# A change to a kernel

A Trainium2 kernel in raw Bass. Each change is traced through the code before it is run; then its result is given, and at the end why.

## The inputs

From the reference program:

~~~python
kernel_name = 'mk_seq_postln_d1_jaxref_r4_957358'
_drawn_inputs = setup_inputs
def setup_inputs(seed: int=0):
    np.random.seed(seed)
    _w = jnp.asarray
    def _L0_attn_setup():
        import jax, jax.numpy as jnp
        import numpy as np
        N_HEAD = 16
        def _rope_cos_sin(T, D):
            half = D // 2
            i = jnp.arange(half, dtype=jnp.float32)
            alpha = 1.0 / 10000.0 ** (2.0 * i / D)
            ang = jnp.arange(T, dtype=jnp.float32)[:, None] * alpha
            return (jnp.cos(ang), jnp.sin(ang))
        def _apply_rope(t, cos, sin):
            half = t.shape[-1] // 2
            xr, xi = (t[..., :half], t[..., half:])
            return jnp.concatenate([xr * cos - xi * sin, xr * sin + xi * cos], axis=-1)
        key = jax.random.key(seed)
        ks = jax.random.split(key, 5)
        B, T, C = (4, 512, 256)
        s = 0.02
        x = jax.random.normal(ks[0], (B, T, C), jnp.float32)
        wq = jax.random.normal(ks[1], (C, C), jnp.float32) * s
        wk = jax.random.normal(ks[2], (C, C), jnp.float32) * s
        wv = jax.random.normal(ks[3], (C, C), jnp.float32) * s
        wp = jax.random.normal(ks[4], (C, C), jnp.float32) * s
        zb = jnp.zeros((C,), jnp.float32)
        return {'x': x, 'wq': wq, 'bq': zb, 'wk': wk, 'bk': zb, 'wv': wv, 'bv': zb, 'wp': wp, 'bp': zb}
    _L0_attn_in = _L0_attn_setup()
    def _L0_ffn_setup():
        import jax, jax.numpy as jnp
        import numpy as np
        TOP_K = 8
        NUM_EXPERTS = 32
        HIDDEN = 256
        EXPERT_DIM = 128
        key = jax.random.key(seed)
        k1, k2, k3, k4 = jax.random.split(key, 4)
        hidden_states = jax.random.normal(k1, (1, 512, HIDDEN), dtype=jnp.float32)
        gate_w = jax.random.normal(k2, (NUM_EXPERTS, HIDDEN), dtype=jnp.float32) * 0.02
        gate_up_w = jax.random.normal(k3, (NUM_EXPERTS, 2 * EXPERT_DIM, HIDDEN), dtype=jnp.float32) * 0.02
        down_w = jax.random.normal(k4, (NUM_EXPERTS, HIDDEN, EXPERT_DIM), dtype=jnp.float32) * 0.02
        return {'hidden_states': hidden_states, 'gate_w': gate_w, 'gate_up_w': gate_up_w, 'down_w': down_w}
    _L0_ffn_in = _L0_ffn_setup()
    _d = {'L0_attn_x': _L0_attn_in['x'], 'L0_attn_wq': _L0_attn_in['wq'], 'L0_attn_bq': _L0_attn_in['bq'], 'L0_attn_wk': _L0_attn_in['wk'], 'L0_attn_bk': _L0_attn_in['bk'], 'L0_attn_wv': _L0_attn_in['wv'], 'L0_attn_bv': _L0_attn_in['bv'], 'L0_attn_wp': _L0_attn_in['wp'], 'L0_attn_bp': _L0_attn_in['bp'], 'L0_ffn_gate_w': _L0_ffn_in['gate_w'], 'L0_ffn_gate_up_w': _L0_ffn_in['gate_up_w'], 'L0_ffn_down_w': _L0_ffn_in['down_w']}
    _x0 = _d['L0_attn_x']
    _d['L0_attn_x'] = jax.random.normal(jax.random.fold_in(jax.random.key(seed), 1), (16, 512, 256), dtype=_x0.dtype)
    del _x0
    return _d
def setup_inputs(seed=0):
    import zlib
    import numpy as np
    out = dict(_drawn_inputs(seed))
    spreads = {'L0_attn_bq': (0.0, 0.8),
     'L0_attn_bk': (0.0, 0.8),
     'L0_attn_bv': (0.0, 0.1),
     'L0_attn_bp': (0.0, 0.1)}
    factors = {'L0_attn_wq': 8.0,
     'L0_attn_wk': 8.0,
     'L0_attn_wv': 4.666,
     'L0_ffn_gate_w': 8.0,
     'L0_ffn_gate_up_w': 8.0,
     'L0_ffn_down_w': 8.0}
    for name, (base, spread) in spreads.items():
        noise = np.random.default_rng([zlib.crc32(name.encode()), seed]).standard_normal(out[name].shape)
        drawn = base * np.exp(spread * noise) if base else spread * noise
        out[name] = jnp.asarray(drawn.astype(out[name].dtype))
    for name, factor in factors.items():
        out[name] = (out[name] * factor).astype(out[name].dtype)
    return out
~~~

## The kernel

This version passes the check below. Parts that the changes do not touch are left out, as marked.

~~~python
from contextlib import ExitStack
import numpy as np
import concourse.bass as bass
import concourse.mybir as mybir
F32 = mybir.dt.float32
# ... lines 6 to 11 stand in the diff
P = 128
B, T, C = 16, 512, 256
H, D = 16, 16
E, F, TOPK = 32, 128, 8
NT = T // P
NC = C // P
# ... lines 18 to 23 left out
DV = D + 1
# ... lines 25 to 60 left out
SLOT_SPLIT = 26
SLOT_LOWER = 29
# ... lines 63 to 70 left out
SCATTER_STEPS = 20
SLOT_WEIGHTS = 31
# ... lines 73 to 75 left out
STEPS = 32
LE = STEPS // NQ
PLACES = [(4, 0), (5, 1), (6, 0), (6, 2), (7, 0), (7, 1), (7, 2), (0, 1), (1, 0), (1, 1), (1, 2)]
MSLOT = {at: m for m, at in enumerate(PLACES)}
MHALF = 4
# ... lines 81 to 93 stand in the diff
SLOT0 = [sum(NSLOT[:g]) for g in range(NG + 1)]
# ... lines 95 to 108 stand in the diff
for _ in range(NG):
    TB.append(TB[-1] + 48)
# ... lines 111 to 124 stand in the diff
NXR = 20
def split_slots():
# ... lines 127 to 130 left out
SINGLES = split_slots()
def pieces(n):
    return 2 if SINGLES[n // 2] else 1
def table_columns():
    columns, seen = [], [[0, 0] for _ in range(NG)]
    for n in range(2 * S):
        g = [k for k in range(NG) if SLOT0[k] <= n // 2 < SLOT0[k + 1]][0]
        kind = int(SINGLES[n // 2])
        columns.append([TAB0[g] + kind * NPAIR[g] + seen[g][kind] + b for b in range(pieces(n))])
        seen[g][kind] += pieces(n)
# ... lines 141 to 147 stand in the diff
    return max(k for k in range(end) if k % NYR == r)
def uses_before(n):
    return [k for k in range(n) if HOMES[k] == HOMES[n]]
def loaded(n):
    return 16 * sum(pieces(k) for k in uses_before(n) + [n])
GROUP_OF = [g for g in range(NG) for _ in range(NSLOT[g])]
def batch_group(b):
    return [g for g, (lo, hi) in enumerate(GROUPS) if lo <= b < hi][0]
def table_of(i):
    return [g for g, (lo, hi) in enumerate(GROUPS) if hi == i]
# ... lines 158 to 164 stand in the diff
def prep_step(i, e):
    if e % LE != PREP_K:
# ... lines 167 to 171 left out
def odd_plan():
    bank, at = {}, [0]
# ... lines 174 to 189 left out
    for i in range(B + 2):
        for e in range(STEPS):
# ... lines 192 to 219 left out
            if prep_step(i, e):
# ... lines 221 to 224 left out
                if stage == 1 and p in (2, 3):
                    take(i, "fin", p - 2)
    return bank
ODD_BANK = odd_plan()
# ... lines 229 to 241 stand in the diff
        def sem(name):
            return ctx.enter_context(nc.semaphore(name))
# ... lines 244 to 246 left out
        wqT = sb("wqT", [P, NC, C])
        wkT = sb("wkT", [P, NC, C])
        wvT = sb("wvT", [P, NC, C])
        wpT = sb("wpT", [P, NC, C])
        gateT = sb("gateT", [P, NC, E])
        cosT = sb("cosT", [P, T])
        sinT = sb("sinT", [P, T])
# ... lines 254 to 261 left out
        before = sb("before", [P, P], BF16)
# ... lines 263 to 267 left out
        sm, ve, rs, rinv, rc = tiny[:, 20:24], tiny[:, 24:28], tiny[:, 28:32], tiny[:, 32:34], tiny[:, 34:36]
        nb = tiny[:, 36:40]
# ... lines 270 to 277 stand in the diff
        vx = sb("vx", [P, 2 * VW])
        pT = [sb("pT0", [P, 4, T]), sb("pT1", [P, 4, T - P])]
        work = sb("work", [P, 3 * T])
        xin = sb("xin", [P, NT, C])
        xTden = sb("xTden", [P, NC, T])
# ... lines 283 to 286 left out
        yev = sb("yev", [P, T])
        mn = sb("mn", [P, NT, 4])
        mr = sb("mr", [P, NT, 4])
        mp = sb("mp", [P, NT, 3, 4], BF16)
        mrow = sb("mrow", [12, T], BF16)
# ... lines 292 to 298 stand in the diff
        lg2 = sb("lg2", [P, NT, E])
# ... lines 300 to 313 stand in the diff
        ztab = sb("ztab", [1, NG, E], I32)
        spare = sb("spare", [P, RW])
        biasp = spare[:, :].bitcast(BF16)[:, 0:C]
# ... lines 317 to 322 stand in the diff
        mm = prep[:, 3 * C:3 * C + E]
        mgu = prep[:, 3 * C + E:3 * C + 3 * E].rearrange("p (e m) -> p e m", e=E)
# ... lines 325 to 329 left out
        def flat(v):
            return v.rearrange("p a t -> p (a t)")
        row_homes = [(qs.rearrange("p r h t -> p (r h t)"), 5), (ks.rearrange("p r h t -> p (r h t)"), 5),
                     (flat(pT[1][:, :, :]), 2), (pbuf[:, :, :, :].rearrange("p r a t -> p (r a t)"), 2),
                     (flat(xTden[:, :, :]), 1), (flat(ynum[:, :, :]), 1), (flat(qf[:, :, :]), 1), (flat(x1[:, :, :]), 1),
                     (flat(xin[:, :, :]), 1), (spare[:, :], 1)]
        def row_views(dt, width):
            return [home.bitcast(dt)[:, k * 2 * width:(k + 1) * 2 * width].rearrange("p (m c) -> p m c", m=2)
                    for home, count in row_homes for k in range(count)]
# ... lines 339 to 353 stand in the diff
        ps = ctx.enter_context(nc.psum_tensor("ps", [P, 8, 512], F32))
        BANK_G, BANK_U, BANK_PV, BANK_X = (0, 1), (2, 3), 7, (4, 5)
        s_cst = sem("s_cst")
        s_wnat = sem("s_wnat")
        s_row = [sem("s_row0"), sem("s_row1")]
        s_drow = [sem("s_drow0"), sem("s_drow1")]
        s_set = sem("s_set"); s_id = sem("s_id"); s_ones = sem("s_ones")
        s_wT = sem("s_wT"); s_wev = sem("s_wev")
        s_sv = sem("s_sv"); s_mid = sem("s_mid")
        s_scl = sem("s_scl"); s_str = sem("s_str"); s_shi = sem("s_shi"); s_slo = sem("s_slo")
        s_mm = sem("s_mm"); s_dtr = sem("s_dtr"); s_dev = sem("s_dev"); s_dm = sem("s_dm")
        s_fin = sem("s_fin"); s_rb = sem("s_rb"); s_rcb = sem("s_rcb")
        s_dsc = sem("s_dsc"); s_dhi = sem("s_dhi"); s_dlo = sem("s_dlo")
        s_xin = sem("s_xin"); s_p1t = sem("s_p1t"); s_xT = sem("s_xT")
        s_p1q = sem("s_p1q"); s_rope = sem("s_rope"); s_pp = sem("s_pp"); s_rot = sem("s_rot"); s_part = sem("s_part"); s_rest = sem("s_rest"); s_spl2 = sem("s_spl2"); s_qkw = sem("s_qkw")
        s_p1v = sem("s_p1v"); s_vx = sem("s_vx")
        s_stk = [sem(f"s_stk{k}") for k in range(3)]
        s_mx = sem("s_mx"); s_red = sem("s_red"); s_spl = sem("s_spl")
        s_mt = sem("s_mt"); s_mr = sem("s_mr")
        s_md = [sem(f"s_md{k}") for k in range(3)]
        s_st = sem("s_st"); s_exp = sem("s_exp"); s_pv = sem("s_pv"); s_yv = sem("s_yv")
        s_yw = sem("s_yw"); s_yd = sem("s_yd"); s_dn = sem("s_dn"); s_rw = sem("s_rw")
        s_xr = sem("s_xr"); s_yn = sem("s_yn"); s_yr = sem("s_yr"); s_prj = sem("s_prj")
        s_ln1 = sem("s_ln1"); s_rs1 = sem("s_rs1"); s_nb = sem("s_nb"); s_bmm = sem("s_bmm"); s_bias = sem("s_bias"); s_x1 = sem("s_x1"); s_x1s = sem("s_x1s")
        s_x1t = sem("s_x1t"); s_x1T = sem("s_x1T"); s_gt = sem("s_gt"); s_ve = sem("s_ve")
        s_rt = sem("s_rt"); s_le = sem("s_le"); s_rank = sem("s_rank"); s_val = sem("s_val"); s_idx = sem("s_idx"); s_w8 = sem("s_w8")
        s_scat = sem("s_scat"); s_tail = sem("s_tail")
        s_tcomp = sem("s_tcomp"); s_ttr = sem("s_ttr"); s_tab = sem("s_tab")
        s_hi = sem("s_hi"); s_lo = sem("s_lo")
        s_xs = [sem(f"s_xs{k}") for k in range(NXR)]
        s_xt = sem("s_xt"); s_xe = sem("s_xe")
        s_g = sem("s_g"); s_u = sem("s_u"); s_d = sem("s_d")
# ... lines 386 to 398 stand in the diff
        def parts(b, n):
            return first_parts if (b, n) == (0, 1) else pbuf[:, :, :, :]
# ... lines 401 to 404 left out
        def wait(eng, s, value):
            if value > 0:
                eng.wait_ge(s, value)
        def has(i, lo, hi):
            return lo <= i <= hi
# ... lines 410 to 422 left out
        def along(v, n):
            return v.rearrange("p (m o) -> p m o", o=1).to_broadcast([P, v.shape[1], n])
# ... lines 425 to 429 left out
        class Table:
            def __init__(self, eng, row, top):
                self.eng, self.row, self.top = eng, row, top
                self.regs = [[eng.alloc_register(f"block_{row}_{kind}_{k}") for k in range(NREG)] for kind in range(2)]
                self.values = {}
            def load(self, c):
                g = [k for k in range(NG) if TAB0[k] <= c < TAB0[k + 1]][0]
                kind = int(c >= TAB0[g] + NPAIR[g])
                first, total = TAB0[g] + kind * NPAIR[g], (NPAIR[g], NSINGLE)[kind]
                j = (c - first) // NREG * NREG
                count = min(NREG, total - j)
                if j == 0:
                    wait(self.eng, s_tab, g + 1)
                self.eng.load(self.regs[kind][0:count], tab[self.row:self.row + 1, first + j:first + j + count])
                for k in range(count):
                    self.values[first + j + k] = self.eng.snap(self.regs[kind][k], min_val=0, max_val=self.top[g])
            def __call__(self, n, b):
                c = COLUMNS[n][b]
                if c not in self.values:
                    self.load(c)
                return self.values[c]
        block = ctx.enter_context(nc.Block())
        @block.sync
        def _(sp):
            def constants():
                for dst, src in ((cosT[:, :], cos_t), (sinT[:, :], sin_t)):
                    sp.dma_start(dst, src).then_inc(s_cst, 16)
                for dst, src in ((bqc, bq), (bkc, bk)):
                    for r in range(2):
                        sp.dma_start(dst[:, r:r + 1], src.rearrange("(h r j o) -> r h j o", h=H, r=2, o=1)[r]).then_inc(s_cst, 16)
# ... lines 460 to 462 left out
                sp.dma_start(x1[:, 0, 0:P], mask_h[0]).then_inc(s_cst, 16)
                sp.dma_start(x1[:, 1, 0:P], mask_h[1]).then_inc(s_cst, 16)
                sp.dma_start(route[:, :], route_h).then_inc(s_cst, 16)
            sp.dma_start(ident[:, :], ident_h).then_inc(s_id, 16)
# ... lines 467 to 473 left out
            constants()
            for e in range(2):
# ... lines 476 to 482 stand in the diff
                    wait(sp, s_qkw, 192 * (b + 1))
                wait(sp, s_st, NU * (m - 2))
                for n, dst in enumerate((qs, ks)):
                    sp.dma_start(dst[0:KS, r, :, :],
# ... lines 487 to 515 left out
            def write_parts(b, n):
                runs = (((0, 3, 0), (3, 2, 0), (5, 1, 0)), ((0, 3, 0), (3, 2, 1), (5, 1, 2)))[n]
                wait(sp, s_pp, 2 * b + n + 1)
                dst = parts_dram[b, n].rearrange("(p r a) t -> r p a t", r=2, a=6)
                for half in range(2):
                    for at, count, part in runs:
                        src = parts(b, n)[:, half, part:part + count, :] if n == 0 else \
# ... lines 523 to 529 stand in the diff
                    wait(sp, s_tab, g + 1)
                if e % NREG == 0:
# ... lines 532 to 538 stand in the diff
                g = GROUP_OF[n // 2]
                if n == 2 * SLOT0[g]:
                    wait(sp, s_scat, 512 * GROUPS[g][1])
                    wait(sp, s_tail, 16 * (NG + E * (g + 1)))
# ... lines 543 to 546 left out
                if n == LATER:
                    wait(sp, s_x1s, 16 * NB)
                    wait(sp, s_x1t, 2 * NB)
                    wait(sp, s_lo, NB)
                    wait(sp, s_prj, 2 * NB)
# ... lines 552 to 572 stand in the diff
                    wait(sp, s_x1s, 16 * NB)
                    wait(sp, s_rcb, 1)
                    wait(sp, s_dlo, E // 2)
                wait(sp, s_cmb, 7 * (q - 2) + 5)
                sp.dma_start(x1r[:, q % 2, :], x1_dram[b, t * P:(t + 1) * P, :]).then_inc(s_x1r[q % 2], 16)
            def rows_out(q):
                b, t = q // NT, q % NT
                wait(sp, s_nrm, q + 1)
                sp.dma_start(out[b, t * P:(t + 1) * P, :], fin[q % (2 * NT)]).then_inc(s_os[q % (2 * NT)], 16)
# ... lines 582 to 602 left out
            for i in range(NB):
                nxt = has(i, 0, NB - 2)
                for e in range(STEPS):
# ... lines 606 to 613 left out
                    if i > 0:
                        end_of_batch(i, e)
# ... lines 616 to 622 stand in the diff
                tails(i, e)
# ... lines 624 to 635 stand in the diff
                        sum_rows(q + 2)
            for q in range((B - 1) * NT - 1, B * NT):
                rows_out(q)
            for r in range(2 * NT):
                sp.wait_ge(s_os[r], 16 * B * NT // (2 * NT))
        @block.gpsimd
        def _(pool):
# ... lines 643 to 645 left out
            def rsqrt(b):
                wait(pool, s_ln1, LN * b + LN)
                nc.gpsimd.tensor_scalar(ve[:, :], mv[:, :, 1], 1.0, EPS, ALU.mult, ALU.add).then_inc(s_ve, 1)
                wait(pool, s_ve, b + 1)
                nc.gpsimd.tensor_tensor(rs[:, :], ve[:, :], mhalf[:, :], ALU.pow).then_inc(s_rs1, 1)
# ... lines 651 to 653 left out
            def scatter(b, j):
                g, t, k = batch_group(b), j // TOPK, j % TOPK
                if j == 0:
                    wait(pool, s_idx, b + 1)
                    wait(pool, s_lo, b + 1)
                    wait(pool, s_w8, WT * (b + 1))
                at = idx[:, b, t * TOPK + k:t * TOPK + k + 1]
                pool.indirect_dma_start(xsort[g][:, :], bass.IndirectOffsetOnAxis(ap=at, axis=0),
# ... lines 662 to 688 stand in the diff
                wait(pool, s_nrm, NT * (b - 1))
                nc.gpsimd.tensor_tensor(lrs[:, half * NT:(half + 1) * NT], lve[:, half * NT:(half + 1) * NT], mhalf[:, :],
                                        ALU.pow).then_inc(s_rs2, 1)
# ... lines 692 to 694 left out
            pool.wait_ge(s_ones, 1)
# ... lines 696 to 702 stand in the diff
                if e == SLOT_RSQRT and has(i, 1, NB):
                    rsqrt(i - 1)
                if e == SLOT_STORE and has(i, 1, NB):
                    store_x1(i - 1)
# ... lines 707 to 719 stand in the diff
            class Odd:
# ... lines 721 to 734 left out
            for n, m in enumerate((0, 1)):
                xpose4(n, lambda k: x1T[:, m, (k % 2) * C + (k // 2) * P:(k % 2) * C + (k // 2) * P + P]).then_inc(s_wT, 1)
# ... lines 737 to 875 left out
            expert = Table(pe, 0, [E - 1] * NG)
# ... lines 877 to 890 left out
            def gate_or_up(s, m):
# ... lines 892 to 900 left out
                for a in range(2):
                    n = 2 * s + a
                    r, width = n % NXT, BLK // pieces(n)
                    if m == 0:
                        wait(pe, s_xe, n + 1)
                    for b in range(pieces(n)):
                        e, rows = expert(n, b), slice(b * width, (b + 1) * width)
# ... lines 908 to 1013 left out
        def _(act):
            def actv(o, i, f, **k):
                return nc.scalar.activation(o, i, f, **k)
# ... lines 1017 to 1079 left out
            def values(b, v):
# ... lines 1081 to 1083 left out
                dst = vx[:, at:at + 2 * H * DV].rearrange("p (m h d) -> p m h d", m=2, h=H)
# ... lines 1085 to 1101 left out
            def upper_rows(b):
                wait(act, s_x1, NT * (b + 1))
                wait(act, s_scat, 512 * b)
                actv(xhl[:, :, 0:C], x1[:, :, :], ACT.Copy).then_inc(s_hi, 1)
            def attention_out(i, g):
# ... lines 1107 to 1109 left out
                actv(yev[:, :], ps[:, BANK_PV, :], ACT.Copy).then_inc(s_yv, 1)
            def attention_store(i, g):
                wait(act, s_yv, NQ * i + g + 1)
                act.dma_start(att_dram[i, 4 * g:4 * g + 4].rearrange("h w d t -> (h w d) t"), yev[:, :]).then_inc(s_yw, 16)
            expert = Table(act, 0, [E - 1] * NG)
            def block_copy(n):
# ... lines 1116 to 1121 left out
                actv(xT[:, n % NXT, :, :].rearrange("p k t -> p (k t)"), ps[:, BANK_X[n % 2], :].bitcast(F16), ACT.Copy).then_inc(s_xe, 1)
            def tanh(s):
                wait(act, s_g, s + 1)
                wait(act, s_h, s - 1)
                width = BLK // pieces(2 * s)
                for a in range(2):
                    for b in range(pieces(2 * s)):
# ... lines 1129 to 1134 stand in the diff
                actv(hh[:, s % 2, :], hf[:, s % 2, :], ACT.Copy).then_inc(s_hh, 1)
            def rows_copy(n):
# ... lines 1137 to 1141 left out
                else:
                    wait(act, s_ys[n % NYR], stored(n - NYR))
                for m in range(2):
                    actv(ysb[n % NYR][:, m, :], ps[:, y_bank(n), m * C:(m + 1) * C], ACT.Copy,
                         scale=xw[HOMES[n]][:, m, bass.ds(expert(n, m % pieces(n)), 1)]).then_inc(s_yc[n % NYR], 1)
# ... lines 1147 to 1192 left out
            for k in range(S + LAG):
# ... lines 1194 to 1205 left out
                    x1_out(i - 1, SLOT_X1_OUT.index(e))
                if k < S:
# ... lines 1208 to 1215 stand in the diff
        def _(dve):
            V = nc.vector
            dve.wait_ge(s_id, 16)
            dve.wait_ge(s_cst, N_CST)
            V.tensor_copy(identb[:, :], ident[:, :]).then_inc(s_set, 1)
            V.tensor_copy(identh[:, :], ident[:, :]).then_inc(s_set, 1)
            V.tensor_copy(maskq[:, :], x1[:, 0, 0:P]).then_inc(s_set, 1)
            V.tensor_copy(maskk[:, :], x1[:, 1, 0:P]).then_inc(s_set, 1)
            V.tensor_scalar(before[:, :], x1[:, 0, 0:P], 0.0, None, ALU.is_lt).then_inc(s_set, 1)
            V.memset(ones[:, :], 1.0).then_inc(s_set, 1)
            V.memset(mhalf[:, :], -0.5).then_inc(s_set, 1)
# ... lines 1227 to 1232 stand in the diff
            def measure(stage, e):
                if stage == 0:
                    r = e % 2
                    dve.wait_ge(s_row[r], 16 * (e // 2 + 1))
                    V.tensor_reduce(mx2[:, r, :], rows_gu(r), axis=AX.X, op=ALU.max,
# ... lines 1238 to 1261 left out
                    V.tensor_reduce(rinv[:, :], ps[:, odd_bank("fin", 0), 0:C].rearrange("p (m f) -> p m f", m=NC), axis=AX.X,
                                    op=ALU.max).then_inc(s_mid, 1)
# ... lines 1264 to 1312 left out
            def reduce_unit(at, m):
# ... lines 1314 to 1316 left out
                V.tensor_reduce(mn[:, tt, h0:h0 + nh],
                                ps[:, odd_bank("max", at, m), 0:nh * n].rearrange("p (a n) -> p a n", a=nh),
                                axis=AX.X, op=ALU.max, negate=True).then_inc(s_red, 1)
# ... lines 1320 to 1343 left out
            def router_mask(b):
# ... lines 1345 to 1348 left out
                V.tensor_tensor(lg[:, :, :], lg[:, :, :], along(v8[:, :, 0], E), ALU.subtract).then_inc(s_rt, 1)
            def rank_in(b):
                wait(dve, s_rank, b + 1)
                wait(dve, s_tcomp, TB[len([1 for lo, hi in GROUPS if hi <= b])])
                at = VT * b
                k = ps[:, odd_bank("rank", b), 0:(NT + 1) * E].rearrange("p (t e) -> p t e", t=NT + 1)
                V.tensor_tensor(val[:, :, :], k[:, 0:NT, :], under(base[:, :], NT), ALU.add).then_inc(s_val, 1)
                wait(dve, s_val, at + 1)
                V.tensor_tensor(val[:, :, :], val[:, :, :], msk, ALU.mult).then_inc(s_val, 1)
                V.tensor_tensor(base[:, :], base[:, :], k[:, NT, :], ALU.add).then_inc(s_val, 1)
# ... lines 1359 to 1362 left out
                V.tensor_scalar(idx[:, b, :], pos8[:, :, :].rearrange("p t k -> p (t k)"), -1.0, None,
                                ALU.add).then_inc(s_idx, 1)
            def router_weights(b):
                n = [WT * b]
                def step(ins):
                    n[0] += 1
                    ins.then_inc(s_w8, 1)
                    wait(dve, s_w8, n[0])
                wait(dve, s_le, b + 1)
                step(V.tensor_tensor(le[:, :, :], le[:, :, :], msk, ALU.mult))
                step(V.tensor_reduce(sm[:, :], le[:, :, :], axis=AX.X, op=ALU.add))
# ... lines 1374 to 1379 stand in the diff
                    n[0] += 1
                    ins.then_inc(s_tcomp, 1)
                    wait(dve, s_tcomp, n[0])
                def running(src):
                    step(V.tensor_copy(cum[0][:, 16:], src))
                    for k in range(5):
                        at, to = cum[k % 2], cum[1 - k % 2]
# ... lines 1387 to 1396 left out
                if part == 0:
                    b = GROUPS[g][1] - 1
                    wait(dve, s_val, VT * (b + 1))
                    wait(dve, s_w8, WT * (b + 1))
# ... lines 1401 to 1445 left out
            def ln_stats(b, v):
                tiles = range(2 * v, 2 * v + 2)
# ... lines 1448 to 1458 left out
            def lower_rows(b):
                wait(dve, s_hi, b + 1)
                V.tensor_tensor(xhl[:, :, C:2 * C], x1[:, :, :], xhl[:, :, 0:C], ALU.subtract).then_inc(s_lo, 1)
            def gated(s):
                wait(dve, s_th, tanhs(s))
                V.scalar_tensor_tensor(out=hf[:, s % 2, :], in0=hf[:, s % 2, :], scalar=1.0, in1=ps[:, BANK_G[s % 2], :],
                                       op0=ALU.add, op1=ALU.mult).then_inc(s_t1, 1)
# ... lines 1466 to 1474 left out
            expert = Table(dve, 0, [E - 1] * NG)
            def rows_copy(n):
# ... lines 1477 to 1481 left out
                else:
                    wait(dve, s_ys[n % NYR], stored(n - NYR))
                for m in range(2):
                    V.tensor_scalar(ysb[n % NYR][:, m, :], ps[:, y_bank(n), m * C:(m + 1) * C],
                                    xw[HOMES[n]][:, m, bass.ds(expert(n, m % pieces(n)), 1)], None, ALU.mult).then_inc(s_yc[n % NYR], 1)
# ... lines 1487 to 1495 stand in the diff
                wait(dve, s_cmb, at + 2)
                wait(dve, s_os[q % (2 * NT)], 16 * (q // (2 * NT)))
                V.tensor_tensor(a, rows[:, 0, :], rows[:, 1, :], ALU.add).then_inc(s_cmb, 1)
                wait(dve, s_cmb, at + 3)
                V.tensor_tensor(a, a, rcb[:, :], ALU.mult).then_inc(s_cmb, 1)
                wait(dve, s_cmb, at + 4)
                wait(dve, s_x1r[r], 16 * (q // 2 + 1))
                V.tensor_tensor(a, a, x1r[:, r, :], ALU.add).then_inc(s_cmb, 1)
                wait(dve, s_cmb, at + 5)
                V.bn_stats(st2, a).then_inc(s_cmb, 1)
                wait(dve, s_cmb, at + 6)
                V.bn_aggr(lmv[:, q % (2 * NT), :], st2).then_inc(s_cmb, 1)
                if q % NT == NT - 1:
                    half = q // NT % 2
                    wait(dve, s_cmb, at + 7)
                    wait(dve, s_rs2, q // NT)
                    V.tensor_scalar(lve[:, half * NT:(half + 1) * NT], lmv[:, half * NT:(half + 1) * NT, 1], EPS, None,
                                    ALU.add).then_inc(s_ve2, 1)
# ... lines 1514 to 1569 left out
            V.tensor_tensor(bias[:, :], bias[:, :], ps[:, BANK_PV, 0:C], ALU.add).then_inc(s_bias, 1)
# ... lines 1571 to 1577 left out
            def end_of_batch(i, e):
# ... lines 1579 to 1585 left out
                if e == SLOT_MEAN:
# ... lines 1587 to 1597 stand in the diff
                    for t in table_of(i - 1):
                        block_table(t, e - SLOT_TABLE)
            for i in range(NB):
                for e in range(STEPS):
# ... lines 1602 to 1622 left out
            for k in range(NK):
# ... lines 1624 to 1632 left out
                if 0 <= k - LAG < S:
                    rows_copy(2 * (k - LAG) + 1)
                for q in TILES_AT.get(k, ()):
                    total(q)
                    if q >= NT:
                        last_norm(q - NT)
# ... lines 1639 to 1644 stand in the diff
                last_norm(q)
def tables():
    i = np.arange(HALF, dtype=np.float32)
    alpha = (np.float32(1.0) / np.power(np.float32(10000.0), np.float32(2.0) * i / np.float32(D))).astype(np.float32)
    ang = np.arange(T, dtype=np.float32)[:, None] * alpha
    rows = np.tile(ang.T, (H, 1))
    cos_t, sin_t = np.cos(rows).astype(np.float32), np.sin(rows).astype(np.float32)
# ... lines 1652 to 1662 stand in the diff
    import concourse.bacc as _bacc
    from concourse.bass_utils import run_bass_kernel_spmd as _run
    nc = _bacc.Bacc("TRN2", target_bir_lowering=False, num_devices=1, dynamic_dma_scratch_size=8192)
    arrays = {name: np.ascontiguousarray(inputs[name]) for name in _INS}
# ... lines 1667 to 1672 left out
~~~

## The check

Each version is built for the chip and then run in the instruction-level simulator with its race detector on. The run must end, and the outputs must be finite and agree with the reference within bounds. A version can fail by a data race, a semaphore race, a deadlock, NaN or inf, wrong values, a read of memory that it has not written, or a refusal by the build. The simulator fills memory that was never written with NaN and refuses most reads of bytes that still belong to an earlier tile.

## Change 1, to the kernel above

~~~diff
--- before.py
+++ after.py
@@ -6,6 +6,7 @@
 BF16 = mybir.dt.bfloat16
 F16 = mybir.dt.float16
 I32 = mybir.dt.int32
+I16 = mybir.dt.int16
 ALU = mybir.AluOpType
 ACT = mybir.ActivationFunctionType
 AX = mybir.AxisListType
@@ -81,13 +82,15 @@
 SPLIT, TURN, TURN_OUT, ROWS_K = (1, 2), (3, 2), 3, 4
 PREP_K = 2
 BLK, UNIT = 256, 128
-GROUPS = ((0, 5), (5, 10), (10, 14), (14, 16))
+GROUPS = ((0, 7), (7, 13), (13, 16))
 NG = len(GROUPS)
 GMAX = max(hi - lo for lo, hi in GROUPS)
 RS = [(hi - lo) * T + UNIT for lo, hi in GROUPS]
-NDUMMY = 32
-NROW = [E * rs + NDUMMY * BLK + UNIT for rs in RS]
+NROW = [E * rs + BLK for rs in RS]
+DUMP = GMAX * T * TOPK
+YROWS = DUMP + UNIT
 MB = GMAX * T // UNIT
+NBW = E * MB // 2
 NPAIR = [(hi - lo) * T * TOPK // BLK - E // 2 for lo, hi in GROUPS]
 NSINGLE = 2 * E
 NSLOT = [n // 2 + NSINGLE // 4 for n in NPAIR]
@@ -95,14 +98,15 @@
 S = SLOT0[-1]
 LAG = 2
 TWO_Y = 2 * STEPS
-RW = 2 * C + 2 * E
+RW = 2 * C + 3 * E
 NXT = 4
-NYR = 4
+NYR = 7
+NIDX = 16
 NYG = 3
 NREG = 8
 RT = 11
 VT = 7
-WT = 4
+WT = 11
 NTAB = [n + NSINGLE for n in NPAIR]
 TAB0 = [sum(NTAB[:g]) for g in range(NG + 1)]
 TB = [0]
@@ -111,14 +115,27 @@
 def plan():
     tiles_at, at = {}, 0
     for g, (lo, hi) in enumerate(GROUPS):
-        at = max(at, 10 * (SLOT0[g + 1] + 8))
+        start = SLOT0[g + 1] + FIRST_TILE
+        room = 10 * (SLOT0[g + 2] - SLOT0[g + 1]) if g + 2 <= NG else 0
+        pace = max(10, room // ((hi - lo) * NT))
+        at = max(at, 10 * start)
         for q in range(lo * NT, hi * NT):
             tiles_at.setdefault(at // 10, []).append(q)
-            at += TILE_PACE
+            at += pace
     return tiles_at
-TILE_PACE = 20
+FIRST_TILE, FIRST_LOAD = 9, 6
 TILES_AT = plan()
+TILE_SLOT = {q: k for k, tiles in TILES_AT.items() for q in tiles}
 FIRST_SUM, NK = min(TILES_AT), max(TILES_AT) + 1
+def loads_plan():
+    at, last = {}, 0
+    for q in range(B * NT):
+        g = [k for k, (lo, hi) in enumerate(GROUPS) if lo <= q // NT < hi][0]
+        last = max(last, SLOT0[g + 1] + FIRST_LOAD, TILE_SLOT[q - NYG] + 1 if q >= NYG else 0)
+        at.setdefault(last, []).append(q)
+    return at
+LOADS_AT = loads_plan()
+DENSE = SLOT0[NG - 1]
 LATER = (2 * SLOT0[1] - 20) // 14 * 14
 EARLY_HOMES, LATE_HOMES = list(range(14)), list(range(14, 20)) + list(range(10, 14))
 HOMES = [EARLY_HOMES[n % 14] if n < LATER else LATE_HOMES[(n - LATER) % 10] for n in range(2 * S)]
@@ -141,7 +158,14 @@
     return columns
 COLUMNS = table_columns()
 def stored(n):
-    return 16 * sum(pieces(k) for k in range(n % NYR, n + 1, NYR))
+    return 32 * (n // NYR + 1)
+def indexed(n):
+    return sum(pieces(k) for k in range(n + 1))
+def scatters_at(k):
+    early = [(B - 2, j) for j in range(NT * TOPK) if (j // 6 if j < 12 else 2 + (j - 12) * 34 // 20) == k]
+    return early + [(B - 1, j) for j in range(NT * TOPK) if LATE_SCATTER + j * 3 // 2 == k]
+LATE_SCATTER = 46
+LATE_SPLIT, LATE_LOWER, LATE_WEIGHTS = 37, 38, 40
 def tanhs(s):
     return sum(pieces(n) for n in range(2 * s + 2))
 def last_of(r, end):
@@ -158,7 +182,7 @@
 def y_bank(n):
     return (6, 7)[n % 2] if n // 2 >= TWO_Y else 7
 def y_on_vector(n):
-    return n % 2 == 1 and (n // 2 + LAG < FIRST_SUM or SINGLES[n // 2])
+    return n % 2 == 1 and (n // 2 + LAG < DENSE or SINGLES[n // 2])
 def max_group(i, e):
     n = NQ * i + e // LE + (2 if e % LE >= MHALF else 1)
     return n if n < NQ * B else None
@@ -229,13 +253,13 @@
 def odd_bank(*job):
     return ODD_BANK[job]
 def build(nc, x, wq, bq, wk, bk, wv, bv, wp, bp, gate_w, gate_up_w, down_w,
-          cos_t, sin_t, ident_h, mask_h, route_h, zeros_h, out, NB=B):
+          cos_t, sin_t, ident_h, mask_h, route_h, pads_h, out, NB=B):
     parts_dram = nc.dram_tensor("qk_parts", [B, 2, H * KS, T], BF16, kind="Internal").ap()
     att_dram = nc.dram_tensor("attention", [B, H, 2, D, T], F32, kind="Internal").ap()
     x1_dram = nc.dram_tensor("x1_scratch", [B, T, C], F32, kind="Internal").ap()
     rec_dram = nc.dram_tensor("reciprocals", [B, H, T], F32, kind="Internal").ap()
     xsort = [nc.dram_tensor(f"x_sorted{k}", [NROW[k], RW // 2], I32, kind="Internal").ap() for k in range(NG)]
-    ysort = [nc.dram_tensor(f"y_sorted{k}", [NROW[k], C], I32, kind="Internal").ap() for k in range(NG)]
+    ytok = [nc.dram_tensor(f"y_tokens{k}", [YROWS, C], I32, kind="Internal").ap() for k in range(NG)]
     with ExitStack() as ctx:
         def sb(name, shape, dt=F32):
             return ctx.enter_context(nc.sbuf_tensor(name, shape, dt))
@@ -270,8 +294,10 @@
         rcb = sb("rcb", [P, C])
         bias = rcb
         mhalf = sb("mhalf", [P, NT])
-        route = sb("route", [P, 2 + NG * E + MB])
+        route = sb("route", [P, 2 + NG * E + MB + NT + GMAX])
         jcol, m256 = [route[:, k:k + 1] for k in range(2)], route[:, 2 + NG * E:2 + NG * E + MB]
+        tile_row = route[:, 2 + NG * E + MB:2 + NG * E + MB + NT]
+        lane_row = [route[:, 2 + NG * E + MB + NT + k:2 + NG * E + MB + NT + k + 1] for k in range(GMAX)]
         base0 = [route[:, 2 + g * E:2 + (g + 1) * E] for g in range(NG)]
         stacks = sb("stacks", [P, 2, 3, 4, T], BF16)
         qs, ks = (stacks[:, n, :, :, :] for n in range(2))
@@ -292,7 +318,7 @@
         x1 = sb("x1", [P, NT, C])
         x1T = sb("x1T", [P, NC, T])
         eq = x1T[:, :, :].rearrange("p a t -> p (a t)")
-        nbm = eq[:, 0:E * MB].rearrange("p (e m) -> p e m", e=E)
+        nbm = eq[:, 0:NBW].bitcast(BF16).rearrange("p (e m) -> p e m", e=E)
         st = sb("st", [P, NT, 6])
         mv = sb("mv", [P, NT, 2])
         lg = sb("lg", [P, NT, E])
@@ -300,14 +326,16 @@
         v8 = sb("v8", [P, NT, 8])
         mk = sb("mk", [P, 2 * NT + 1, E], BF16)
         msk = mk[:, NT:2 * NT, :]
+        order = [sb(f"order{k}", [P, NT, 16 + E], BF16) for k in range(2)]
+        yidx = sb("yidx", [P, 2 * NIDX], I32)
         le = lg
         val = lg2
         pos8 = v8
         base = sb("base", [P, E])
         idx = sb("idx", [P, B, NT * TOPK], I32)
-        cum = [eq[:, at:at + 16 + E] for at in (E * MB, E * MB + 16 + E)]
-        units, nbk, taken, left = (eq[:, E * MB + 2 * (16 + E) + k * (E + 1):E * MB + 2 * (16 + E) + (k + 1) * (E + 1) - 1] for k in range(4))
-        taken_end = eq[:, E * MB + 2 * (16 + E) + 2 * (E + 1):E * MB + 2 * (16 + E) + 3 * (E + 1)]
+        cum = [eq[:, at:at + 16 + E] for at in (NBW, NBW + 16 + E)]
+        units, nbk, taken, left = (eq[:, NBW + 2 * (16 + E) + k * (E + 1):NBW + 2 * (16 + E) + (k + 1) * (E + 1) - 1] for k in range(4))
+        taken_end = eq[:, NBW + 2 * (16 + E) + 2 * (E + 1):NBW + 2 * (16 + E) + 3 * (E + 1)]
         cnt = lg2[:, 0, :]
         ind = lg2[:, 1, :]
         tab = sb("tab", [3, TAB0[-1]], I32)
@@ -317,6 +345,7 @@
         xhl = sb("xhl", [P, NT, RW], F16)
         xhl_words = xhl[:, :, :].rearrange("p t c -> p (t c)")
         xhl_w = xhl_words.bitcast(F32).rearrange("p (t c) -> p t c", t=NT)[:, :, C:C + E]
+        xhl_dest = xhl_words.bitcast(I16).rearrange("p (t c) -> p t c", t=NT)[:, :, 2 * C + 2 * E:2 * C + 3 * E]
         xhl_rows = xhl_words.bitcast(I32).rearrange("p (t c) -> p t c", t=NT)
         prep = sb("prep", [P, 3 * C + 3 * E + 8])
         mxd, rinvb, rwide = (prep[:, k * C:(k + 1) * C] for k in range(3))
@@ -339,15 +368,16 @@
         xnat = row_views(F16, RW)
         xw = [v[:, :, C:C + E] for v in row_views(F32, RW // 2)]
         xrows = row_views(I32, RW // 2)
+        xdest = [v[:, :, 2 * C + 2 * E:2 * C + 3 * E] for v in row_views(I16, RW)]
         yg = stacks[:, :, :, :, :].rearrange("p n r h t -> p (n r h t)").bitcast(F32).rearrange("p (r k c) -> p r k c", r=NYG, k=TOPK)
         xT = pT[0][:, :, :].rearrange("p h t -> p (h t)").bitcast(F16).rearrange("p (r k t) -> p r k t", r=NXT, k=2 * NC)
         hf = vx[:, 0:2 * T].rearrange("p (r t) -> p r t", r=2)
         hh = vx[:, 2 * T:3 * T].bitcast(F16).rearrange("p (r t) -> p r t", r=2)
         hl = vx[:, 3 * T:4 * T].bitcast(F16).rearrange("p (r t) -> p r t", r=2)
         ysb = [home[:, k * 2 * C:(k + 1) * 2 * C].rearrange("p (m c) -> p m c", m=2)
-               for home, count in ((work, 3), (yev, 1)) for k in range(count)]
-        fin = [home[:, k * C:(k + 1) * C] for home in (x1T[:, :, :].rearrange("p a t -> p (a t)"), xhl_words.bitcast(F32))
-               for k in range(NT)]
+               for home, count in ((work, 3), (yev, 1), (cosT, 1), (sinT, 1), (flat(wvT[:, :, :]), 1)) for k in range(count)]
+        fin = [home[:, k * C:(k + 1) * C] for home, count in ((flat(x1T[:, :, :]), NT), (flat(wqT[:, :, :]), 2), (flat(wkT[:, :, :]), 2))
+               for k in range(count)]
         lmv = prep[:, 2 * C:2 * C + 4 * NT].rearrange("p (r k) -> p r k", r=2 * NT)
         lve, lrs = (prep[:, 2 * C + (4 + 2 * k) * NT:2 * C + (6 + 2 * k) * NT] for k in range(2))
         x1r = prep[:, 0:2 * C].rearrange("p (r c) -> p r c", r=2)
@@ -386,13 +416,14 @@
         s_th = sem("s_th"); s_t1 = sem("s_t1"); s_t2 = sem("s_t2"); s_hh = sem("s_hh"); s_h = sem("s_h")
         s_yc = [sem(f"s_yc{k}") for k in range(NYR)]
         s_ys = [sem(f"s_ys{k}") for k in range(NYR)]
+        s_iy = sem("s_iy")
         s_yg = [sem(f"s_yg{k}") for k in range(NYG)]
         s_x1r = [sem("s_x1r0"), sem("s_x1r1")]
         s_cmb = sem("s_cmb"); s_ve2 = sem("s_ve2"); s_rs2 = sem("s_rs2"); s_nrm = sem("s_nrm")
         s_os = [sem(f"s_os{k}") for k in range(2 * NT)]
         N_CST = 16 * (2 + 4 + 3 + 2 + 1)
         N_WNAT = 16 * (4 + 3)
-        N_SET = 12
+        N_SET = 14
         LN = 10
         def rotated(b, n):
             return x1T if (b, n) == (0, 1) else qf
@@ -476,7 +507,7 @@
                 load_rows(sp, e)
             for g in range(NG):
                 sp.dma_start(xsort[g][E * RS[g]:E * RS[g] + UNIT, :].rearrange("(a b) c -> a (b c)", a=16),
-                             zeros_h.rearrange("(a b) c -> a (b c)", a=16)).then_inc(s_tail, 16)
+                             pads_h.rearrange("(a b) c -> a (b c)", a=16)).then_inc(s_tail, 16)
             def load_stack(m):
                 b, g, r = m // NQ, m % NQ, m % 3
                 if g == 0:
@@ -523,7 +554,6 @@
                             parts(b, n)[:, half, part:part + 1, :].to_broadcast([P, count, T])
                         sp.dma_start(dst[half][:, at:at + count, :], src).then_inc(s_qkw, 16)
             x_row = Table(sp, 1, [E * rs for rs in RS])
-            y_row = Table(sp, 2, [n - BLK for n in NROW])
             tail_regs = [sp.alloc_register(f"tail_{k}") for k in range(NREG)]
             def clear_tail(g, e):
                 if e == 0:
@@ -532,7 +562,7 @@
                     sp.load(tail_regs, ztab[0:1, g, e:e + NREG])
                 row = sp.snap(tail_regs[e % NREG], min_val=0, max_val=NROW[g] - UNIT)
                 sp.dma_start(xsort[g][bass.ds(row, UNIT), :].rearrange("(a b) c -> a (b c)", a=16),
-                             zeros_h.rearrange("(a b) c -> a (b c)", a=16)).then_inc(s_tail, 16)
+                             pads_h.rearrange("(a b) c -> a (b c)", a=16)).then_inc(s_tail, 16)
             def block_in(n):
                 if n >= 2 * S:
                     return
@@ -552,21 +582,22 @@
                     wait(sp, s_yn, 2 * NB)
                 for k in uses_before(n)[-1:]:
                     wait(sp, s_yc[k % NYR], 2 * (k // NYR + 1))
+                    wait(sp, s_iy, indexed(k))
                 if pieces(n) == 1:
                     src = xsort[g][bass.ds(x_row(n, 0), BLK), :].rearrange("(p m) c -> p m c", m=2)
                     sp.dma_start(xrows[HOMES[n]], src).then_inc(s_xs[HOMES[n]], 16)
                     return
                 for m in range(2):
                     sp.dma_start(xrows[HOMES[n]][:, m, :], xsort[g][bass.ds(x_row(n, m), UNIT), :]).then_inc(s_xs[HOMES[n]], 16)
-            def block_out(n):
-                wait(sp, s_yc[n % NYR], 2 * (n // NYR + 1))
-                rows = ysort[GROUP_OF[n // 2]]
-                if pieces(n) == 1:
-                    dst = rows[bass.ds(y_row(n, 0), BLK), :].rearrange("(p m) c -> p m c", m=2)
-                    sp.dma_start(dst, ysb[n % NYR].bitcast(I32)).then_inc(s_ys[n % NYR], 16)
-                    return
-                for m in range(2):
-                    sp.dma_start(rows[bass.ds(y_row(n, m), UNIT), :], ysb[n % NYR][:, m, :].bitcast(I32)).then_inc(s_ys[n % NYR], 16)
+            def sum_in(q):
+                g, r = batch_group(q // NT), q % NYG
+                first = q - GROUPS[g][0] * NT
+                if first == 0:
+                    for k in range(NYR):
+                        wait(sp, s_ys[k], stored(last_of(k, 2 * SLOT0[g + 1])))
+                wait(sp, s_cmb, 7 * (q - NYG) + 3)
+                rows = ytok[g][first * P * TOPK:(first + 1) * P * TOPK, :].rearrange("(p k) c -> p k c", k=TOPK)
+                sp.dma_start(yg[:, r, :, :].bitcast(I32), rows).then_inc(s_yg[r], 16)
             def sum_rows(q):
                 b, t = q // NT, q % NT
                 if q == 0:
@@ -616,7 +647,7 @@
                     tails(i, e)
             for n in range(6):
                 block_in(n)
-            for k in range(NK):
+            for k in range(NK + 1):
                 i, e = NB + k // STEPS, k % STEPS
                 if i == NB:
                     end_of_batch(i, e)
@@ -624,12 +655,12 @@
                 for a in range(2):
                     if k < S:
                         block_in(2 * k + 6 + a)
-                    if 0 <= k - LAG < S:
-                        block_out(2 * (k - LAG) + a)
                 if k == FIRST_SUM - 3:
                     sum_rows(0)
                     sum_rows(1)
-                for q in TILES_AT.get(k, ()):
+                for q in LOADS_AT.get(k, ()):
+                    sum_in(q)
+                for q in TILES_AT.get(k - 1, ()):
                     if q > NT:
                         rows_out(q - NT - 1)
                     if q + 2 < B * NT:
@@ -662,27 +693,18 @@
                                         xhl_rows[:, t, :], None).then_inc(s_scat, 16)
             def scatters(i, e):
                 for j in range(NT * TOPK):
-                    if i < NB and j * SCATTER_STEPS // (NT * TOPK) == e:
+                    if j * SCATTER_STEPS // (NT * TOPK) == e:
                         k = e % LE
                         wait(pool, s_st, NU * (NQ * i + e // LE) + UNIT_OF[k // 2, 2 * (k % 2)] + 1)
                         scatter(i - 2, j)
-                    if i >= NB and j // 2 == e:
-                        wait(pool, s_g, (i - NB) * STEPS + e + 1)
-                        scatter(i - 2, j)
-            def gather(q):
-                b, t, r = q // NT, q % NT, q % NYG
-                g = batch_group(b)
-                if q == 0:
-                    for k in range(NYR):
-                        wait(pool, s_yc[k], 2 * (last_of(k, 2 * SLOT0[1]) // NYR + 1))
-                if q == GROUPS[g][0] * NT:
-                    for k in range(NYR):
-                        wait(pool, s_ys[k], stored(last_of(k, 2 * SLOT0[g + 1])))
-                wait(pool, s_cmb, 7 * (q - NYG) + 3)
-                for k in range(TOPK):
-                    at = idx[:, b, t * TOPK + k:t * TOPK + k + 1]
-                    pool.indirect_dma_start(yg[:, r, k, :].bitcast(I32), None, ysort[g][:, :],
-                                            bass.IndirectOffsetOnAxis(ap=at, axis=0)).then_inc(s_yg[r], 16)
+            def rows_to_tokens(n):
+                g = GROUP_OF[n // 2]
+                wait(pool, s_iy, indexed(n))
+                for m in range(2):
+                    c = 2 * (n % NIDX) + m
+                    wait(pool, s_yc[n % NYR], 2 * (n // NYR) + m + 1)
+                    pool.indirect_dma_start(ytok[g][:, :], bass.IndirectOffsetOnAxis(ap=yidx[:, c:c + 1], axis=0),
+                                            ysb[n % NYR][:, m, :].bitcast(I32), None).then_inc(s_ys[n % NYR], 16)
             def last_rsqrt(b):
                 half = b % 2
                 wait(pool, s_ve2, b + 1)
@@ -696,7 +718,7 @@
             nc.gpsimd.memset(vx[:, :], 1.0).then_inc(s_ones, 1)
             pool.wait_ge(s_set, N_SET)
             def routing(i, e):
-                if has(i, 2, NB + 1):
+                if has(i, 2, NB - 1):
                     scatters(i, e)
                 if e == 2 and i + 2 < NB:
                     load_x(i + 2)
@@ -707,13 +729,18 @@
             for i in range(NB):
                 for e in range(STEPS):
                     routing(i, e)
-            for k in range(2 * STEPS):
-                routing(NB + k // STEPS, k % STEPS)
-            for q in range(B * NT):
-                gather(q)
-                if q > NT and q % NT == 1:
-                    last_rsqrt(q // NT - 1)
-            last_rsqrt(B - 1)
+            norms = {TILE_SLOT[b * NT + NT - 1] + 1: b for b in range(B)}
+            for k in range(NK + 1):
+                if k < 2 * STEPS:
+                    routing(NB + k // STEPS, k % STEPS)
+                if 0 <= k - LAG < S:
+                    for a in range(2):
+                        rows_to_tokens(2 * (k - LAG) + a)
+                for b, j in scatters_at(k):
+                    wait(pool, s_g, k + 1)
+                    scatter(b, j)
+                if k in norms:
+                    last_rsqrt(norms[k])
         @block.tensor
         def _(pe):
             mmul = nc.tensor.matmul
@@ -1129,6 +1156,17 @@
                         at = a * BLK + b * width
                         actv(hf[:, s % 2, at:at + width], ps[:, BANK_G[s % 2], at:at + width], ACT.Tanh,
                              scale=mgh[:, bass.ds(expert(2 * s + a, b), 1)]).then_inc(s_th, 1)
+                for a in range(2):
+                    row_indices(2 * s + a)
+            def row_indices(n):
+                wait(act, s_xs[HOMES[n]], loaded(n))
+                if n >= NIDX:
+                    wait(act, s_ys[(n - NIDX) % NYR], stored(n - NIDX))
+                width = 2 // pieces(n)
+                for b in range(pieces(n)):
+                    c = 2 * (n % NIDX) + b
+                    actv(yidx[:, c:c + width].rearrange("p (m o) -> p m o", o=1),
+                         xdest[HOMES[n]][:, b:b + width, bass.ds(expert(n, b), 1)], ACT.Copy).then_inc(s_iy, 1)
             def upper(s):
                 wait(act, s_t2, s + 1)
                 wait(act, s_d, 2 * (s - 1))
@@ -1208,8 +1246,8 @@
                     block_copy(2 * k + 3)
                 if k >= LAG:
                     rows_copy(2 * (k - LAG) + 1)
-                if e == SLOT_SPLIT and i == NB:
-                    upper_rows(i - 1)
+                if k == LATE_SPLIT:
+                    upper_rows(NB - 1)
                 if e == SLOT_EXP and i == NB:
                     router_exp(i - 1)
         @block.vector
@@ -1227,6 +1265,8 @@
             V.memset(mk[:, 0:NT, :], 0.0).then_inc(s_set, 1)
             V.memset(mk[:, 2 * NT, :], 0.0).then_inc(s_set, 1)
             V.tensor_copy(base[:, :], base0[0]).then_inc(s_set, 1)
+            for k in range(2):
+                V.memset(order[k][:, :, 0:16], 0.0).then_inc(s_set, 1)
             for kc in range(NC):
                 V.tensor_copy(x1[:, 2 + kc, 0:P], bvc[:, kc:kc + 1].to_broadcast([P, P])).then_inc(s_set, 1)
             dve.wait_ge(s_set, N_SET)
@@ -1374,6 +1414,13 @@
                 step(V.reciprocal(sm[:, :], sm[:, :]))
                 wait(dve, s_scat, 512 * b)
                 step(V.tensor_tensor(xhl_w, le[:, :, :], along(sm[:, :], E), ALU.mult))
+                step(V.tensor_copy(order[0][:, :, 16:], msk))
+                for k in range(5):
+                    at, to = order[k % 2], order[1 - k % 2]
+                    step(V.tensor_tensor(to[:, :, 16:], at[:, :, 16:], at[:, :, 16 - 2 ** k:16 + E - 2 ** k], ALU.add))
+                lane = lane_row[b - GROUPS[batch_group(b)][0]]
+                step(V.scalar_tensor_tensor(out=xhl_dest, in0=order[1][:, :, 16:], scalar=lane, in1=along(tile_row, E),
+                                            op0=ALU.add, op1=ALU.add))
             def block_table(g, part):
                 n = [TB[g] + (0, 7, 13, 17, 27, 33, 40, 43)[part]]
                 def step(ins):
@@ -1487,9 +1534,7 @@
             def total(q):
                 a, at, r = fin[q % (2 * NT)], 7 * q, q % 2
                 rows = yg[:, q % NYG, :, :]
-                if q == 0:
-                    wait(dve, s_scat, 512 * NB)
-                wait(dve, s_yg[q % NYG], 16 * TOPK * (q // NYG + 1))
+                wait(dve, s_yg[q % NYG], 16 * (q // NYG + 1))
                 V.tensor_tensor(rows[:, 0:4, :], rows[:, 0:4, :], rows[:, 4:8, :], ALU.add).then_inc(s_cmb, 1)
                 wait(dve, s_cmb, at + 1)
                 V.tensor_tensor(rows[:, 0:2, :], rows[:, 0:2, :], rows[:, 2:4, :], ALU.add).then_inc(s_cmb, 1)
@@ -1587,11 +1632,11 @@
                     mean_column(i - 1)
                 if e in SLOT_CHOICE:
                     router_choice(i - 1, SLOT_CHOICE.index(e))
-                if e == SLOT_LOWER:
+                if e == SLOT_LOWER and i < NB:
                     lower_rows(i - 1)
                 if e == SLOT_MASK:
                     router_mask(i - 1)
-                if e == SLOT_WEIGHTS:
+                if e == SLOT_WEIGHTS and i < NB:
                     router_weights(i - 1)
             def end_of_routing(i, e):
                 if 0 <= e - SLOT_TABLE < 8:
@@ -1639,6 +1684,10 @@
                 odd_job(i, e, 2)
                 if i == NB:
                     end_of_batch(i, e)
+                if k == LATE_LOWER:
+                    lower_rows(NB - 1)
+                if k == LATE_WEIGHTS:
+                    router_weights(NB - 1)
                 if i <= NB + 1:
                     end_of_routing(i, e)
             for q in range((B - 1) * NT, B * NT):
@@ -1652,11 +1701,14 @@
     r = np.arange(P)
     above = np.where(r[None, :] > r[:, None], np.float32(NEG), np.float32(0))
     route = np.concatenate([r[:, None], r[:, None] + P] + [np.tile(np.arange(E) * rs + 1, (P, 1)) for rs in RS] +
-                           [np.tile(np.arange(MB) * UNIT, (P, 1))], 1)
+                           [np.tile(np.arange(MB) * UNIT, (P, 1)), np.tile(np.arange(NT) * P * TOPK, (P, 1)),
+                            r[:, None] * TOPK + np.arange(GMAX)[None, :] * T * TOPK - 1], 1)
+    pads = np.zeros((UNIT, RW), np.int16)
+    pads[:, 2 * C + 2 * E:] = DUMP + r[:, None]
     return {"cos_t": cos_t, "sin_t": sin_t, "ident_h": np.eye(P, dtype=np.float32),
             "mask_h": np.ascontiguousarray(np.stack([above, above.T])),
             "route_h": np.ascontiguousarray(route.astype(np.float32)),
-            "zeros_h": np.zeros((UNIT, RW // 2), np.int32)}
+            "pads_h": pads.view(np.int32)}
 _INS = ["L0_attn_x", "L0_attn_wq", "L0_attn_bq", "L0_attn_wk", "L0_attn_bk", "L0_attn_wv", "L0_attn_bv",
         "L0_attn_wp", "L0_attn_bp", "L0_ffn_gate_w", "L0_ffn_gate_up_w", "L0_ffn_down_w"]
 def kernel(**inputs):
~~~

### Trace

1. The hunks, in order:
 - I16; three GROUPS; NROW, DUMP, YROWS, NBW; RW, NYR 7, NIDX, WT 11.
 - plan, loads_plan, DENSE; `stored`, `indexed`, `scatters_at`; `y_on_vector`.
 - `ytok` for `ysort`, `pads_h` for `zeros_h`; wider `route`; `nbm` in BF16; `order`, `yidx`, `xhl_dest`, `xdest`; `ysb` and `fin` homes.
 - `s_iy`, N_SET 14.
 - SP: `block_out` leaves, `sum_in` comes. Pool: `gather` leaves, `rows_to_tokens` comes.
 - ACT: `row_indices`, LATE_SPLIT. DVE: seven steps in `router_weights`, LATE_LOWER, LATE_WEIGHTS, `total` waits. Host tables.

2. Sizes of the groups. NPAIR = 112-16 = 96, 96-16 = 80, 48-16 = 32. NSLOT = 64, 56, 32; SLOT0 = 0, 64, 120, 152. Units per group are at most total/128+32, and minus 2*NPAIR that leaves 64 = NSINGLE. Pairs are never short, since the sum of floor(units/2) is at least total/256-16. Pair reads therefore never use the dummy area; a dummy single reads 128 rows from E*rs, exactly the UNIT rows written from `pads_h`. NROW = E*rs+256 holds them.

3. Does the destination number fit? `order[0]` receives the 0/1 mask. The five shifts 1, 2, 4, 8, 16 write order[1], [0], [1], [0], [1], so the inclusive sum ends in `order[1]`, which is what is read. Values 1..8 are exact in BF16. The result is t*1024 + r*8 - 1 + lane*4096 + rank. The largest is 6*4096+3*1024+127*8+7 = 28671, and DUMP+127 = 28799, below 32767. Both fp32 and int16 hold them. The left pads 0:16 are zeroed in two new memsets, and N_SET goes from 12 to 14.

4. WT: mult, reduce, reciprocal, mult, copy, five adds, one scalar_tensor_tensor = 11. Each step waits on its own increment. `xhl_dest` is written after `wait(dve, s_scat, 512 * b)`, and scatter waits s_w8 at WT*(b+1). That orders both sides.

5. Layout. RW = 608 halves, 304 words. Weights are at words 256..287, destinations at halves 576..607: disjoint and complete. A row view takes 2*608*2 = 2432 bytes: five in qs take 12160 of 12288, two in pT[1] take 4864 of 6144, and `spare` is 608*4 = 2432, exact. `yg` is 3*8*256*4 = 24576, all of `stacks`. In `eq`, 448+96+132 = 676 of 1024 words. The units code between is left out; an is-greater mask in BF16 would be exact.

6. `row_indices`: ACT reads int16 from SBUF and writes int32 to SBUF with Copy, fp32 inside, exact. For a pair, n=0, columns 0 and 1 are written by one instruction and s_iy becomes 1 = indexed(0). For a single, each b gives one. Pool waits indexed(n). Slot reuse: n=16 waits s_ys[0] at stored(0) = 32. SP's reload of a home waits s_yc and `s_iy, indexed(k)`, so DMA cannot overwrite `xdest` early.

7. `ysb` ring. n=0 has m=0,1, each +16 on s_ys[0]: 32 = stored(0). n=7 rewrites slot 0 after 32; its end is 64 = stored(7). Pool's waits on s_yc[0] are 1, 2, then 3, 4. Only the full sum of two DMAs is waited for, as the Trainium skill on DMA asks when transfers share a semaphore. cosT, sinT and wvT are 512 words = 2C. Their last readers serve attention inputs, and rows_copy(4) comes at k=4 of the later phase behind matmul results; the n<NYR branch is left out.

8. `sum_in`: q=0 comes at k=64+6 = 70 and waits all seven s_ys through n=127, whose scatters stand at Pool's k=65. That closes ytok write before read. It also covers `yg` over old row homes: LATER = 98, so the stack homes belong only to n below 98. `yg` slot reuse waits s_cmb 7*(q-3)+3, after the third add has consumed the rows.

9. Does the new interleaving lock? Tiles stand at 73, 75, ..., group 1 from 129 at 1.3 slots, group 2 at 161..172; NK = 173. rsqrt of batch 0 is at Pool's 80, and DVE's last_norm(0) is at total(4), slot 81. At step k Pool needs rows_copy of that k, which DVE issues before its tiles. The last rsqrt is at 173, inside range(174). SP loads q+3 one slot after total(q), and loads for blocks run about three steps ahead. No cycle appears.

10. Late batches. Batch 14 scatters finish issue at k = 2+19*34//20 = 34; `upper_rows(15)` at 37 waits s_scat 7680, lower 38, weights 40, and batch 15 scatters at 46..92. block_in(98) at SP's k=46 waits s_lo NB, set at 38. block_in(240) at k=117 waits all 8192. But `block_table` part 0 waits s_w8 at WT*16 on DVE itself: is router_weights(15) earlier? It is if SLOT_TABLE is at least 8, since the late call precedes end_of_routing. That constant is left out, and so stays open.

11. Removed `wait(dve, s_scat, 512 * NB)` in `total` protected `fin` in xhl. `fin` now lives in x1T, wqT and wkT, none of them a scatter source, so the reason is gone. wqT and wkT are 2C words each, and their matmuls ended before k=0; x1T's last table use is on DVE near k=64 at latest, before tile 0 at 73.

12. Pads: do two writes meet? Inside one scatter pad rows have distinct r, so no index repeats, which the Trainium skill on DMA requires. Across scatters, partial units of two experts, on different ysb slots, both write DUMP+r with nothing ordering them. The bytes are never read: sum_in stops at row 28671 at most. The passing code has many unordered scatters into one xsort, so whole-tensor overlap is not what is flagged; there the rows were disjoint, here the dump rows coincide. Whether that counts as a race is not settled by a printed line.

13. Forecast. Values, counts and orders of the live data close. The riskiest new access is the Pool scatter into `ytok`, closed for readers by `wait(sp, s_ys[k], stored(last_of(...)))`. What remains is the shared dump rows, then the hidden SLOT_TABLE. A pass is the likelier result, with a data race as the main alternative.

Verdict before the run: it passes the check (chance of passing: 66 in 100).

### Result

The version failed with a data race.

~~~text
RaceCondition: Single-core race (core 0)
WRITE(y_tokens0) without proper synchronization with prior op WRITE(y_tokens0) that updates s_ys6 to 16, but this WRITE only waited on s_ys6 >= 0. Both are SDMA packets (numbered per (queue, engine) ring, over the whole run, in the order their producers registered them): prior is packet #505 on SWDGE queue 0 (qPoolDynamic) engine 9; current is packet #506 on SWDGE queue 0 (qPoolDynamic) engine 12: different SDMA engines of one queue, and nothing but a waited semaphore orders packets across engines. Remedy: wait the earlier DMA's semaphore before issuing the later one, or keep every packet of o [cut]
Prior Instruction I-7547 :  PL DMACopy out=[dt.int32@y_tokens0_set:[[256, 28800], [1, 256]]] in=[dt.int32@wvT_set:[[512, 128], [1, 256]], dt.int32@yidx_set+12:[[32, 128], [1, 1]], R[Pool_last_index_7545]] queue=qPoolDynamic mode=Copy oob_is_err=True cce_op=AluOpType.bypass single_packet=False ant_dge_precooked=False  update:S[s_ys6]+=16
Current Instruction I-7551 :  PL DMACopy out=[dt.int32@y_tokens0_set:[[256, 28800], [1, 256]]] in=[dt.int32@wvT_set+256:[[512, 128], [1, 256]], dt.int32@yidx_set+13:[[32, 128], [1, 1]], R[Pool_last_index_7549]] queue=qPoolDynamic mode=Copy oob_is_err=True cce_op=AluOpType.bypass single_packet=False ant_dge_precooked=False  update:S[s_ys6]+=16
~~~

## Trying a fix

Step 12 found it: coinciding `DUMP + r` rows in `y_tokens0`. `yidx` +12 and +13 are n=6, m=0 and 1; the current write waited only `s_ys6 >= 0`, the prior reaches 16. Which units are partial depends on data, so ordering every Pool scatter covers all. The remedy is cut.

~~~diff
--- before.py
+++ after.py
@@ -701,7 +701,9 @@
                 g = GROUP_OF[n // 2]
                 wait(pool, s_iy, indexed(n))
+                wait(pool, s_ys[(n - 1) % NYR], stored(n - 1))
                 for m in range(2):
                     c = 2 * (n % NIDX) + m
                     wait(pool, s_yc[n % NYR], 2 * (n // NYR) + m + 1)
+                    wait(pool, s_ys[n % NYR], stored(n) - 32 + 16 * m)
                     pool.indirect_dma_start(ytok[g][:, :], bass.IndirectOffsetOnAxis(ap=yidx[:, c:c + 1], axis=0),
                                             ysb[n % NYR][:, m, :].bitcast(I32), None).then_inc(s_ys[n % NYR], 16)
~~~

For n=6 the second scatter now waits 16, and n=7 waits 32 on `s_ys[6]`; stored(-1) is 0, so n=0 skips. Each wait counts only DMAs already issued, so no cycle is added, and each uncounted increment is issued after it. Ordering makes the shared dump rows harmless, at the price of overlap between scatters. The run had barely entered the expert phase, so a fault later, such as around the left-out SLOT_TABLE or the late batches, may still show. Chance of passing: 73 in 100.

The patched version passed the check.

The run confirms that ordering the token scatters removes the reported race and that no other fault stops the check; the patched version was not run on a chip. It cures the fault with more order than needed: full blocks and two halves of one expert's pair share no dump row, yet now wait too, so all overlap among these scatters is given up. "ordering every Pool scatter" is too wide: scatters into `xsort` gain no wait. The m = 0 form of `stored(n) - 32 + 16 * m` repeats an order that `s_yc` already carries. The dump destinations are another place to mend: distinct rows for pads that can meet would need no such order; this was not tried. The message names the whole tensor and prints no row numbers, and `split_slots` is left out, so it is inferred that the two writes of n=6 meet in dump rows: the host table gives every run of pads the same `DUMP + r`, and live rows have their own.

## Why change 1 failed

The rule follows from the message: sharing a queue does not order packets across its SDMA engines, so these two scatters needed a wait or an explicit drain between them, although nobody reads the coinciding writes.

Before the change, `block_out` wrote rows by table into `ysort`, whose `NDUMMY * BLK` area gave room for separate dummy blocks.

On a chip the original collision touches only rows 28672 and up, while `sum_in` stops at 28671, so the code shows no harm to the output. Not run there.

The trace in hindsight. Step 12 reached the place but left it unsettled, noting that the bytes are never read and that no printed line decides the matter. A write against a write needs an order too. The step's own contrast, disjoint rows in `xsort` against coinciding dump rows, already pointed to a race.

It also named only different `ysb` slots. `rows_to_tokens` issued m = 0 and m = 1 of one block with no `s_ys` wait between them, and the reported pair lies in one slot. Two dummy units, which by step 2 read the same 128 padding rows, would coincide in all 128 destinations.

Step 13 then put a pass above a conflict that the trace had not closed. The order of `block_table` that step 10 left open did not surface in the patched version's check.

To carry over. When padding rows of separate indirect scatters are sent to a shared dump area, compare their destinations across DMAs as well as within one. Coinciding writes of separate DMAs that no wait or explicit drain orders fail this race check even if nobody reads the bytes.
